# A change to a kernel

A Trainium2 kernel in raw Bass. Each change is traced through the code before it is run; then its result is given, and at the end why.

## The inputs

The reference program's inputs, by name, type and shape:

~~~text
L0_attn_x: float32 [2, 2048, 256]
L0_attn_Wq: float32 [256, 256]
L0_attn_bq: float32 [256]
L0_attn_Wk: float32 [256, 256]
L0_attn_bk: float32 [256]
L0_attn_Wv: float32 [256, 256]
L0_attn_bv: float32 [256]
L0_attn_Wo: float32 [256, 256]
L0_attn_bo: float32 [256]
L0_attn_rel_bias: float32 [32, 16]
L0_attn_W1: float32 [256, 256]
L0_attn_b1: float32 [256]
L0_attn_W2: float32 [256, 256]
L0_attn_b2: float32 [256]
L0_ffn_q_node_w: float32 [15, 256]
L0_ffn_q_node_b: float32 [15]
L0_ffn_q_w1: float32 [16, 256, 64]
L0_ffn_q_b1: float32 [16, 64]
L0_ffn_q_w2: float32 [16, 64, 256]
L0_ffn_q_b2: float32 [16, 256]
L0_ffn_k_node_w: float32 [15, 256]
L0_ffn_k_node_b: float32 [15]
L0_ffn_k_w1: float32 [16, 256, 64]
L0_ffn_k_b1: float32 [16, 64]
L0_ffn_k_w2: float32 [16, 64, 256]
L0_ffn_k_b2: float32 [16, 256]
L0_ffn_v_node_w: float32 [15, 256]
L0_ffn_v_node_b: float32 [15]
L0_ffn_v_w1: float32 [16, 256, 64]
L0_ffn_v_b1: float32 [16, 64]
L0_ffn_v_w2: float32 [16, 64, 256]
L0_ffn_v_b2: float32 [16, 256]
~~~

## The kernel

This version passes the check below. Parts that the changes do not touch are left out, as marked.

~~~python
from contextlib import ExitStack
import numpy as np
import concourse.bass as bass
from concourse import mybir
F32 = mybir.dt.float32
BF16 = mybir.dt.bfloat16
F32R = mybir.dt.float32r
I32 = mybir.dt.int32
ALU = mybir.AluOpType
ACT = mybir.ActivationFunctionType
AX_X = mybir.AxisListType.X
P = 128
B, S, D = 2, 2048, 256
N = B * S
C = D // P
TOK = 512
TILES = N // TOK
SUB = TOK // P
FF = 3
DEPTH, LEAF_W = 4, 64
LEAVES, NODES = 2 ** DEPTH, 2 ** DEPTH - 1
HID = LEAVES * LEAF_W
HC = HID // P
QT = S // P
SCALE = D ** -0.5
HEADS, DH = 16, 16
BLOCKS = B * HEADS
RC = D // DH
ROWS = P * RC
TERMS = 3
QKROWS = TERMS * DH
PARTS = 2
BUCKETS, TABLE = 32, 512
BIAS = 3
PASSES = [(0, 0), (1, 0), (0, 1)]
ORDER = (1, 2, 0)
GROUP = 4
SEG = N // P + LEAVES - 1
SEGS = -(-SEG // GROUP) * GROUP
REGION = N + P
NIBBLES = 6
PACKS = SEGS // NIBBLES
EPS = 1e-5
QK_SLOTS, QK_LOW, QK_ONES = 3, P // 2, P // 2 + 32
# ... lines 45 to 51 left out
def rows_of(dram, t):
    return dram[bass.ds(t * TOK, TOK), :].rearrange("(s p) d -> p s d", p=P)
def fff_project(nc, tag, sem, x_in, w, ident, slots, k1T, v0, xs_d, ys_d, fill):
    GT = N // P
    WB, XB, YB = 4, 3, 2
    W1C = LEAF_W + 1
    LA = C * W1C + 1
    LW = LA + D
    FL = FF * LEAVES
    NT = FF * SEG
    PAD = LEAVES // 2
    with ExitStack() as ctx:
        def sb(name, shape, dt=F32):
            return ctx.enter_context(nc.sbuf_tensor(f"{name}_{tag}", shape, dt))
        def ps(name, shape):
            return ctx.enter_context(nc.psum_tensor(f"{name}_{tag}", shape, F32))
        tri = sb("tri", [P, P], BF16)
        onesb = sb("onesb", [P, P], BF16)
        node_w = sb("node_w", [P, C, FF * NODES])
        node_b = sb("node_b", [FF * NODES, 1])
        path = sb("path", [P, FL], BF16)
# ... lines 73 to 79 stand in the diff
        mv = sb("mv", [P, 2, SUB, 2])
        std = sb("std", [P, 2, SUB])
# ... lines 82 to 88 stand in the diff
        whole = sb("whole", [P, 2, FL], I32)
        ends = sb("ends", [P, 2, FF, PAD + LEAVES])
# ... lines 91 to 109 left out
        h_ps = ps("h_ps", [P, 2, 512])
        y_ps = ps("y_ps", [P, 2, 512])
        x_loaded = [sem(f"x_loaded{k}") for k in range(4)]
        constants_in, constants_set, blank = sem("constants_in"), sem("constants_set"), sem("blank")
        ln_moments, ln_std, ln_rstd, xn_ready = (
            sem(n) for n in ("ln_moments", "ln_std", "ln_rstd", "xn_ready"))
        xT_made, xT_copied = sem("xT_made"), sem("xT_copied")
        routed, right_set, paths_made = sem("routed"), sem("right_set"), sem("paths_made")
        chosen, before_step = sem("chosen"), sem("before_step")
        ranked, rank_step, counted = sem("ranked"), sem("rank_step"), sem("counted")
        start_step, slot_step, list_step = sem("start_step"), sem("slot_step"), sem("list_step")
        listed, tiles_set = sem("listed"), sem("tiles_set")
        filled = [sem(f"filled{f}") for f in range(FF)]
# ... lines 123 to 130 left out
        y_stored = [sem(f"y_stored{k}") for k in range(YB)]
        loads = [(ident[:, :], w["ident"]), (node_w[:, :, :], w["node_w"]), (node_b[:, :], w["node_b"]),
                 (tri[:, :], w["tri"]), (path[:, :], w["path"]), (marks[:, :], w["marks"]),
                 (base[:, :, :], w["base"]), (base2[:, :], w["base2"]), (pack[:, :], w["pack"])]
# ... lines 135 to 140 stand in the diff
            i, j = n // SEG, n % SEG
            return ORDER[i], j, i * PER_F + j // GROUP
        def tiles_of(g):
            i, k = g // PER_F, g % PER_F
            return i * SEG + k * GROUP, min(GROUP, SEG - k * GROUP)
        def rows_out(g):
            first, count = tiles_of(g)
            at = first % SEG * P
            return ys_d[ORDER[g // PER_F]][at:at + count * P, :].rearrange("(s p) d -> p s d", p=P), count
        def loaded_by(g):
            return sum(tiles_of(k)[1] for k in range(g % XB, g + 1, XB))
        block = ctx.enter_context(nc.Block())
# ... lines 153 to 159 stand in the diff
                if j == 0:
                    sp.wait_ge(scattered[f], 16 * GT)
                    if fill:
                        sp.wait_ge(filled[f], 32)
                if g >= XB:
                    sp.wait_ge(turned, sum(tiles_of(g - XB)))
                sp.reg_load(at, row_at[0:1, f, j:j + GROUP])
                for k in range(count):
                    first = sp.snap(at[k], min_val=0, max_val=LEAVES * REGION - P)
                    sp.dma_start(xs[:, g % XB, k], xs_d[f][bass.ds(first, P), :]).then_inc(rows_loaded[g % XB], 16)
            def load_leaves(i, some):
                leaves = leaf_w[:, i % 2].rearrange("p (l k) -> p l k", k=LW)
                sp.dma_start(leaves[:, some, 0:LA], w["wa"][ORDER[i]][:, some, :]).then_inc(leaf_w_in[i], 16)
                sp.dma_start(leaves[0:W1C, some, LA:LW], w["wb"][ORDER[i]][:, some, :]).then_inc(leaf_w_in[i], 16)
            def store(g):
                dst, count = rows_out(g)
                sp.wait_ge(y_copied, sum(tiles_of(g)))
                sp.dma_start(dst, y[:, g % YB, 0:count]).then_inc(y_stored[g % YB], 16)
# ... lines 178 to 197 stand in the diff
                for g in range(XB):
                    load_rows(g, at)
                for g in range(GROUPS):
                    if g + XB < GROUPS:
                        load_rows(g + XB, at)
# ... lines 203 to 206 left out
            for k in range(YB):
                sp.wait_ge(y_stored[k], 16 * len(range(k, GROUPS, YB)))
        @block.gpsimd
        def _(pool):
# ... lines 211 to 230 left out
            for i, f in enumerate(ORDER[:2]):
                for k in range(YB):
                    pool.wait_ge(y_stored[k], 16 * len(range(k, (i + 1) * PER_F, YB)))
                for t in range(QT):
                    pool.wait_ge(turned, (i + 2) * SEG - 12 + t if i == 0 else 2 * SEG + 4 + 2 * t)
                    dst = k_rows[:, t * D:(t + 1) * D] if f == 1 else v0[:, t, 1, :].bitcast(F32)
                    pool.indirect_dma_start(dst, None, ys_d[f],
                                            bass.IndirectOffsetOnAxis(slots[:, f, t:t + 1], 0)).then_inc(early_rows, 16)
            pool.wait_ge(early_rows, 16 * 2 * QT)
# ... lines 240 to 246 stand in the diff
                dve.wait_ge(ln_moments, 2 * t + 1)
                if t >= 2:
                    dve.wait_ge(xn_ready, t - 1)
                for s in range(SUB):
                    last = nc.vector.bn_aggr(mv[:, t % 2, s, :], stats[:, s, :])
                last.then_inc(ln_moments, 1)
            def scales(t):
                dve.wait_ge(ln_std, t + 1)
                nc.vector.reciprocal(std[:, t % 2], std[:, t % 2]).then_inc(ln_rstd, 1)
                dve.wait_ge(ln_rstd, 2 * t + 1)
                nc.vector.scalar_tensor_tensor(shift[:, t % 2], mv[:, t % 2, :, 0], -1.0, std[:, t % 2],
                                               ALU.mult, ALU.mult).then_inc(ln_rstd, 1)
            def decide(t):
# ... lines 260 to 262 left out
                nc.vector.tensor_scalar(rightT[0:FF * NODES, t % 2], route_ps[0:FF * NODES, :], node_b[:, :], 0.0,
                                        ALU.add, ALU.is_ge).then_inc(right_set, 1)
            def choose(t):
                dve.wait_ge(paths_made, t + 1)
                nc.vector.tensor_scalar(sel[:, t * SUB * FF:(t + 1) * SUB * FF, :].rearrange("p g l -> p (g l)"),
# ... lines 268 to 282 stand in the diff
                nc.vector.tensor_tensor(rank_of[:, :, :], rank_ps[:, 0:SUB * FL].rearrange("p (g l) -> p g l", l=LEAVES),
                                        sel[:, t * SUB * FF:(t + 1) * SUB * FF, :], ALU.mult).then_inc(rank_step, 1)
                dve.wait_ge(rank_step, 3 * t + 1)
                own = rank[:, t * SUB * FF:(t + 1) * SUB * FF]
                nc.vector.tensor_reduce(own, rank_of[:, :, :], AX_X, ALU.add).then_inc(rank_step, 1)
                dve.wait_ge(rank_step, 3 * t + 2)
                nc.vector.tensor_copy(row_of[:, :, t * SUB:(t + 1) * SUB].rearrange("p f s -> p s f"),
                                      own.rearrange("p (s f) -> p s f", f=FF)).then_inc(rank_step, 1)
            def leaf_starts():
                dve.wait_ge(counted, 1)
                nc.vector.tensor_scalar(whole[:, 0], h_ps[:, 0, 0:FL], float(P - 1), None, ALU.add).then_inc(start_step, 1)
# ... lines 294 to 299 left out
                for k in range(DEPTH):
                    dve.wait_ge(start_step, 3 + k)
                    src, dst, by = ends[:, k % 2], ends[:, (k + 1) % 2], 2 ** k
# ... lines 303 to 310 left out
            def place_tokens(k, f):
                rows = sel[:, :, :].rearrange("p (t f) l -> p t f l", f=FF)[:, :, f, :]
                if k >= 1:
                    dve.wait_ge(slot_step, 3 * k)
                first = shifts[:, f:f + 1, :].broadcast_to([P, GT, LEAVES])
# ... lines 316 to 321 left out
            def list_tiles():
# ... lines 323 to 332 left out
                nc.vector.tensor_reduce(found[:, 1, :], begun[:, :, 1:1 + LEAVES], AX_X, ALU.add).then_inc(list_step, 1)
# ... lines 334 to 336 left out
                nc.vector.tensor_reduce(found[:, 0, :], owned[:, :, :], AX_X, ALU.add).then_inc(list_step, 1)
                dve.wait_ge(list_step, 6)
                nc.vector.tensor_tensor(found[:, 0, :], found[:, 0, :], mark[:, :], ALU.add).then_inc(list_step, 1)
                dve.wait_ge(listed, 1)
                nc.vector.tensor_copy(row_at[:, :, :].rearrange("p f s -> p (f s)"),
                                      route_ps[0:1, 0:FF * SEGS]).then_inc(tiles_set, 1)
# ... lines 343 to 366 stand in the diff
            list_tiles()
            def copy_w1(n, leaves):
# ... lines 369 to 375 left out
                at = dve.snap((packed >> j % NIBBLES * 4 & LEAVES - 1) * LW, min_val=0, max_val=(LEAVES - 1) * LW)
                if n >= WB:
                    dve.wait_ge(h_ready, n - WB + 1)
                nc.vector.tensor_copy(wa[:, n % WB], leaf_w[:, n // SEG % 2, bass.ds(at, LA)]).then_inc(w1_copied, 1)
# ... lines 380 to 397 left out
        def _(act):
            def deviations(t):
                act.wait_ge(ln_moments, 2 * t + 2)
                nc.scalar.activation(std[:, t % 2], mv[:, t % 2, :, 1], ACT.Sqrt, bias=eps[:, :]).then_inc(ln_std, 1)
            def normalise(t):
                act.wait_ge(ln_rstd, 2 * t + 2)
                for s in range(SUB):
                    row = xn[:, t * SUB + s, :]
                    last = nc.scalar.activation(row, row, ACT.Identity, bias=shift[:, t % 2, s:s + 1],
                                                scale=std[:, t % 2, s:s + 1])
                last.then_inc(xn_ready, 1)
            def copy_xT(t):
                act.wait_ge(xT_made, t + 1)
                if t >= 2:
                    act.wait_ge(routed, t - 1)
                nc.scalar.copy(xT[:, t % 2], (xT_ps, h_ps)[t % 2][:, :, :]).then_inc(xT_copied, 1)
# ... lines 414 to 418 left out
            def hidden(n):
                act.wait_ge(h_made, n + 1)
                if n >= 2:
                    act.wait_ge(y_made, n - 1)
# ... lines 423 to 436 stand in the diff
                hidden(n)
# ... lines 438 to 440 left out
        def _(pe):
            def transpose_x(t):
                pe.wait_ge(xn_ready, t + 1)
                if t >= 2:
                    pe.wait_ge(xT_copied, t - 1)
                transpose_tile(nc, xn[:, t * SUB:(t + 1) * SUB], (xT_ps, h_ps)[t % 2], ident).then_inc(xT_made, 1)
# ... lines 447 to 453 left out
            def paths(t):
                pe.wait_ge(right_set, t + 1)
                pe.wait_ge(chosen, t)
                for s in range(SUB):
                    last = nc.tensor.matmul(y_ps[:, 0, s * FL:(s + 1) * FL], rightT[:, t % 2, s * P:(s + 1) * P],
                                            path[:, :], start=True, stop=True)
# ... lines 460 to 474 stand in the diff
                    pe.wait_ge(rows_loaded[g % XB], 16 * loaded_by(g))
                if n >= 2:
                    pe.wait_ge(turn_copied, n - 1)
                for c in range(C):
                    last = nc.tensor.transpose(xT_ps[:, n % 2, c * P:(c + 1) * P],
                                               xs[:, g % XB, j % GROUP, c * P:(c + 1) * P], ident[:, :])
                last.then_inc(turned, 1)
            def list_tiles():
# ... lines 483 to 486 left out
                for f in range(FF):
                    at = FF * SEGS + f * PACKS
# ... lines 489 to 504 left out
            def second_layer(n, at):
# ... lines 506 to 510 left out
                nc.tensor.matmul(y_ps[:, n % 2, 0:D], h[:, n % 2], leaf_w[0:W1C, n // SEG % 2, bass.ds(at + LA, D)],
                                 start=True, stop=True).then_inc(y_made, 1)
# ... lines 513 to 529 stand in the diff
                pe.reg_load(leaves, leaves_at[0:1, :])
                turn(0)
                turn(1)
                for n in range(NT):
                    at = leaf_offset(n, leaves)
                    first_layer(n)
                    if n + 2 < NT:
                        turn(n + 2)
# ... lines 538 to 541 left out
def fff_attend(nc, tag, sem, x_in, ident, slots, k1T, v0, ys_d, x_out):
    STEPS = B * QT
    O_STEPS = 3
    KG = S // 512
    RR = 4
    EARLY = QT // 2
    FQ, FK, FV = 0, 1, 2
    with ExitStack() as ctx:
        def sb(name, shape, dt=F32):
            return ctx.enter_context(nc.sbuf_tensor(f"{name}_{tag}", shape, dt))
# ... lines 552 to 554 left out
        rows = sb("rows", [P, RR, D])
        qT = sb("qT", [P, 2, 2, C, P], F32R)
        x = sb("x", [P, 2, D])
        probs = sb("probs", [P, 2, S])
# ... lines 559 to 563 left out
        rinv = sb("rinv", [P, 1])
# ... lines 565 to 569 left out
        o_ps = ps("o_ps", [P, 512])
        turn_ps = ps("turn_ps", [P, 512])
        stored = sem("x_stored")
        v_gathered = ctx.enter_context(nc.semaphore(f"v_gathered_{tag}"))
        gathered = [ctx.enter_context(nc.semaphore(f"gathered{k}_{tag}")) for k in range(RR)]
        x_loaded = [sem("xr_loaded0"), sem("xr_loaded1")]
# ... lines 576 to 595 left out
        AHEAD = 1 + QT
# ... lines 597 to 601 left out
            def load_x(i):
                sp.dma_start(x[:, i % 2], x_in[i * P:(i + 1) * P, :]).then_inc(x_loaded[i % 2], 16)
# ... lines 604 to 794 left out
        for a, part in ((0, Q_PART[r]), (1, K_PART[r])):
# ... lines 796 to 798 left out
def head_project(nc, tag, x_in, w, y_d, parts_d, v_d, table_d, skew_d, stacks, scan_loaded, ones_set, finished):
    with ExitStack() as ctx:
        def sb(name, shape, dt=F32):
            return ctx.enter_context(nc.sbuf_tensor(f"{name}_{tag}", shape, dt))
# ... lines 803 to 806 left out
        XB, OB = 3, 4
        QK = 2 * C
        BANKS = QK + 2
# ... lines 810 to 816 left out
        eps = sb("eps", [P, 1])
# ... lines 818 to 825 left out
        parts = sb("parts", [P, 2, QK, PARTS, TOK], F32R)
# ... lines 827 to 835 left out
        x_loaded = [sem(f"x_loaded{k}") for k in range(XB)]
        ln_moments, ln_std, ln_scaled, y_ready = (sem(n) for n in ("ln_moments", "ln_std", "ln_scaled", "y_ready"))
# ... lines 838 to 848 left out
            def load_x(t):
                sp.dma_start(x[:, t % XB], rows_of(x_in, t)).then_inc(x_loaded[t % XB], 16)
# ... lines 851 to 897 left out
            def moments(t):
                dve.wait_ge(x_loaded[t % XB], 16 * (t // XB + 1))
                for s in range(SUB):
                    last = nc.vector.bn_stats(stats[:, s, :], x[:, t % XB, s, :])
                last.then_inc(ln_moments, 1)
                dve.wait_ge(ln_moments, 2 * t + 1)
                if t >= 2:
                    dve.wait_ge(y_ready, t - 1)
                for s in range(SUB):
                    last = nc.vector.bn_aggr(mv[:, t % 2, s, :], stats[:, s, :])
                last.then_inc(ln_moments, 1)
            def scales(t):
                dve.wait_ge(ln_std, t + 1)
                nc.vector.reciprocal(std[:, t % 2], std[:, t % 2]).then_inc(ln_scaled, 1)
                dve.wait_ge(ln_scaled, 2 * t + 1)
                nc.vector.scalar_tensor_tensor(shift[:, t % 2], mv[:, t % 2, :, 0], -1.0, std[:, t % 2],
                                               ALU.mult, ALU.mult).then_inc(ln_scaled, 1)
# ... lines 915 to 953 left out
            def deviations(t):
                act.wait_ge(ln_moments, 2 * t + 2)
                nc.scalar.activation(std[:, t % 2], mv[:, t % 2, :, 1], ACT.Sqrt, bias=eps[:, :]).then_inc(ln_std, 1)
            def normalise(t):
                act.wait_ge(ln_scaled, 2 * t + 2)
                if t >= 2:
                    act.wait_ge(yT_made, t - 1)
                    act.wait_ge(y_stored[t % 2], 16 * (t // 2))
                for s in range(SUB):
                    last = nc.scalar.activation(y[:, t % 2, s, :], x[:, t % XB, s, :], ACT.Identity,
                                                bias=shift[:, t % 2, s:s + 1], scale=std[:, t % 2, s:s + 1])
                last.then_inc(y_ready, 1)
# ... lines 966 to 1038 left out
def head_attend(nc, tag, stacks, scan_loaded, ones_set, parts_d, v_d, table_d, skew_d, pos_d, att_d):
    with ExitStack() as ctx:
        def sb(name, shape, dt=F32):
            return ctx.enter_context(nc.sbuf_tensor(f"{name}_{tag}", shape, dt))
# ... lines 1043 to 1046 left out
        SLOTS = QK_SLOTS
        COLS = 32
        LOW = QK_LOW
        KR = QKROWS + PARTS
        QG = ROWS // 512
        UNITS = 2 * BLOCKS
        UC = RC // 2
        PAIR = 2
        UNIT = RC * PAIR
        SCANS = UC * QG
        RING = 2 * SLOTS
        LEAD, LATE = 12, 2
        BANKS, TURNS = 4, 3
        QUADS = P // COLS
        HALF = 512 // 2
        W = B * DH
        POS_AT = LATE - 1
        qs, ks = stacks
        vflat = sb("vflat", [P, 2, D])
# ... lines 1066 to 1072 stand in the diff
        mT = sb("mT", [P, 2, 2 * PARTS * UC])
        oT = sb("oT", [P, RC, COLS])
        rinv = sb("rinv", [P, RC])
        onorm = sb("onorm", [P, D])
        att = sb("att", [P, D])
        band = sb("band", [P, SLOTS, 3, P])
        far = sb("far", [P, SLOTS, 2, P])
        vp = sb("vp", [P, SLOTS, RC, W])
# ... lines 1081 to 1088 left out
        s2_ps = ps("s2_ps", [P, TURNS, 512])
        s1_ps = ps("s1_ps", [P, BANKS, 512])
        o_ps = ps("o_ps", [P, 512])
# ... lines 1092 to 1094 left out
        v_loaded, pos_loaded, v_placed = [sem("v_loaded0"), sem("v_loaded1")], [sem("pos_loaded0"), sem("pos_loaded1")], sem("v_placed")
        s1_made, s1_free = sem("s1_made"), sem("s1_free")
        s2_made, s2_free = sem("s2_made"), sem("s2_free")
        max_step, mT_made, m_loaded = sem("max_step"), sem("mT_made"), sem("m_loaded")
        o_made, turn_step, fin_step = sem("o_made"), sem("turn_step"), sem("fin_step")
        sum_step, pos_stored = sem("sum_step"), [sem("pos_stored0"), sem("pos_stored1")]
        stored = sem("att_stored")
        LOADS = 2 * TERMS
        HEAD_LOADS = 3 + B
        MLOADS = QUADS * PARTS * 2
        MSTEPS = 3
        FSTEPS = 2
        BELOW_STEPS, ABOVE_STEPS = RC + 4, RC + 5
        SUMS = BELOW_STEPS + ABOVE_STEPS
        turn_of = {}
        for half in range(2):
            turn_of["pos", 0, half] = len(turn_of)
        for n in range(BLOCKS):
            for u in (2 * n, 2 * n + 1):
                for c in range(RC):
                    for g in range(PAIR):
                        turn_of["score", u, PAIR * c + g] = len(turn_of)
                    if c == POS_AT and u % 2 == 0 and n // 2 + 1 < HEADS:
# ... lines 1118 to 1126 stand in the diff
        def rows_in(dram, h, b):
            return rows(dram, 2 * h + b).rearrange("t (c d) -> (t c) d", d=DH).rearrange("(g p) d -> p g d", p=P)
# ... lines 1129 to 1131 left out
        def _(sp):
            def load_m(u):
                k = u // 2 % SLOTS
                sp.wait_ge(mT_made, u + 1)
# ... lines 1136 to 1145 stand in the diff
                k = h % SLOTS
                if h >= SKEWED:
# ... lines 1148 to 1153 left out
                for b in range(B):
                    sp.dma_start(vp[:, k, :, b * DH:(b + 1) * DH], rows_in(v_d, h, b)).then_inc(head_loaded[k], 16)
            def store_pos(h, half):
                sp.wait_ge(s2_free, turn_of["pos", h, half] + 1)
                groups = slice(half * RC // 2, (half + 1) * RC // 2)
                for b in range(B):
                    sp.dma_start(rows_in(pos_d, h, b)[:, groups], pos[:, half, groups, b * DH:(b + 1) * DH]).then_inc(
                        pos_stored[h % 2], 16)
# ... lines 1162 to 1164 left out
            load_qk(sp, parts_d, stacks, 1, LOW, score_loaded)
            load_head(1)
            load_head(2)
            load_m(0)
            for half in range(2):
                store_pos(0, half)
            for n in range(BLOCKS):
                if n > 0:
# ... lines 1173 to 1186 stand in the diff
                sp.wait_ge(pos_stored[k], 16 * 2 * B * HEADS // 2)
        @block.gpsimd
# ... lines 1189 to 1202 stand in the diff
                                        unit[:, :, :], ALU.mult).then_inc(v_placed, 1)
            def split(parts, whole, done):
                nc.gpsimd.tensor_copy(parts[0], whole).then_inc(sum_step, 1)
                pool.wait_ge(sum_step, done + 1)
                nc.gpsimd.tensor_tensor(parts[1], whole, parts[0].bitcast(F32), ALU.subtract).then_inc(sum_step, 1)
            def sums_of(h, which, out):
                k, done = h % SLOTS, SUMS * h + which * BELOW_STEPS
                order = (list(range(RC)), list(range(RC))[::-1])[which]
# ... lines 1211 to 1214 left out
                for i in range(1, RC):
                    pool.wait_ge(sum_step, done + i)
                    nc.gpsimd.tensor_tensor(out[:, order[i], :], out[:, order[i - 1], :], out[:, order[i], :],
                                            ALU.add).then_inc(sum_step, 1)
# ... lines 1219 to 1227 left out
            def prepare_above(h):
# ... lines 1229 to 1231 left out
                nc.gpsimd.tensor_tensor(distant[:, 2:RC - 2, :], below[:, 0:RC - 4, :], above[:, 4:RC, :],
                                        ALU.add).then_inc(sum_step, 1)
                nc.gpsimd.tensor_copy(distant[:, 0:2, :], above[:, 2:4, :]).then_inc(sum_step, 1)
                nc.gpsimd.tensor_copy(distant[:, RC - 2:RC, :], below[:, RC - 4:RC - 2, :]).then_inc(sum_step, 1)
                pool.wait_ge(sum_step, done + 3)
                split([distantp[:, k, part] for part in range(PARTS)], distant[:, :, :], done + 3)
# ... lines 1238 to 1255 stand in the diff
            nc.gpsimd.memset(vs[:, :, :, DH:DH + 1], 1.0).then_inc(constants_set, 1)
            nc.gpsimd.tensor_copy(onesr[:, :], unit[:, 0:P // DH, :].rearrange("p c d -> p (c d)")).then_inc(constants_set, 1)
# ... lines 1258 to 1267 left out
            for n in range(BLOCKS):
# ... lines 1269 to 1271 left out
                if n + 1 < BLOCKS:
# ... lines 1273 to 1276 left out
                if ahead < HEADS:
                    (prepare_below, prepare_above)[(n + 1) % 2](ahead)
# ... lines 1279 to 1292 stand in the diff
            def take_turn(turn):
                if turn >= TURNS:
                    pe.wait_ge(s2_free, turn + 1 - TURNS)
# ... lines 1296 to 1312 stand in the diff
            def positions(h, half):
                k = h % SLOTS
                full, mid = RC * W, RC * W // 2
                lo, hi = half * mid, (half + 1) * mid
                pe.wait_ge(sum_step, SUMS * (h + 1))
                out = take_turn(turn_of["pos", h, half])
                def add(weights, values, shift, start=False, stop=False):
                    first, end = max(lo, shift * W), min(hi, full + shift * W)
# ... lines 1321 to 1365 left out
        def _(dve):
            def scan_max(u, e):
                dve.wait_ge(s1_made, SCANS * u + e + 2)
                at = u % RING * SCANS + e
                nc.vector.reduce_max(mx[:, at:at + 2], s1_ps[:, e % BANKS:e % BANKS + 2, :], AX_X).then_inc(s1_free, 1)
            def max_parts(u, i):
                if i == 0:
                    dve.wait_ge(s1_free, SCANS // 2 * (u + 1))
                    at = u % RING * SCANS
# ... lines 1375 to 1413 left out
        def _(act):
            def copy_positions(h, half):
                turn = turn_of["pos", h, half]
                groups = slice(half * RC // 2, (half + 1) * RC // 2)
                act.wait_ge(s2_made, turn + 1)
                if h > 0:
                    act.wait_ge(pos_stored[(h - 1) % 2], 16 * 2 * B * ((h - 1) // 2 + 1))
                nc.scalar.copy(pos[:, half, groups, :].rearrange("p g w -> p (g w)"),
                               s2_ps[:, turn % TURNS, 0:RC * W // 2]).then_inc(s2_free, 1)
            for half in range(2):
                copy_positions(0, half)
            for u in range(UNITS):
                n = u // 2
                for i in range(UNIT):
# ... lines 1428 to 1436 stand in the diff
    with ExitStack() as ctx:
        def sb(name, shape, dt=F32):
            return ctx.enter_context(nc.sbuf_tensor(f"{name}_{tag}", shape, dt))
# ... lines 1440 to 1443 left out
        SLOTS, SKEW = 4, 2
# ... lines 1445 to 1450 left out
        bias = sb("bias", [BIAS, 2, D], BF16)
        ones, onesb = sb("ones", [1, BIAS]), sb("onesb", [BIAS, P], BF16)
        ident = sb("ident", [P, P])
        att, y = (sb(n, [P, SLOTS, SUB, D]) for n in ("att", "y"))
# ... lines 1455 to 1464 left out
        x_loaded = [sem("close_x0"), sem("close_x1")]
        turn_made, turn_copied, bias_step = sem("turn_made"), sem("turn_copied"), sem("bias_step")
        o_made, f_made, r_ready = sem("o_made"), sem("f_made"), sem("r_ready")
        ln_moments, ln_scale, normed_ready = sem("ln_moments"), sem("ln_scale"), sem("normed_ready")
        x_ready, stored = sem("x_ready"), [sem("close_out0"), sem("close_out1")]
# ... lines 1470 to 1490 left out
        def _(sp):
            def load_x(t):
                sp.dma_start(x[:, t % 2], rows_of(x_in, t)).then_inc(x_loaded[t % 2], 16)
            def load(t, which):
                dst, src = which
# ... lines 1496 to 1575 left out
            def deviations(norm):
                n = nth[norm]
                act.wait_ge(ln_moments, 2 * n + 2)
                nc.scalar.activation(std[:, n % 2], mv[:, n % 2, :, 1], ACT.Sqrt).then_inc(ln_scale, 1)
# ... lines 1580 to 1648 left out
            def moments(norm):
                n = nth[norm]
                dve.wait_ge(r_ready, n + 1)
                for s in range(SUB):
                    last = nc.vector.bn_stats(stats[:, s, :], r[:, n % 3, s, :])
                last.then_inc(ln_moments, 1)
                dve.wait_ge(ln_moments, 2 * n + 1)
                if n >= 2:
                    dve.wait_ge(normed_ready, n - 1)
                for s in range(SUB):
                    last = nc.vector.bn_aggr(mv[:, n % 2, s, :], stats[:, s, :])
                last.then_inc(ln_moments, 1)
            def scales(norm):
                n = nth[norm]
                dve.wait_ge(ln_scale, 3 * n + 1)
                nc.vector.reciprocal(std[:, n % 2], std[:, n % 2]).then_inc(ln_scale, 1)
                dve.wait_ge(ln_scale, 3 * n + 2)
                nc.vector.scalar_tensor_tensor(shift[:, n % 2], mv[:, n % 2, :, 0], -1.0, std[:, n % 2],
                                               ALU.mult, ALU.mult).then_inc(ln_scale, 1)
# ... lines 1668 to 1698 left out
def macaron_kernel(nc, x, w, out):
    def dram(name, shape, dt=F32):
        return nc.dram_tensor(name, shape, dt).ap()
    x1, x2 = dram("x1_d", [N, D]), dram("x2_d", [N, D])
    xs_d = [dram(f"xs{f}_d", [LEAVES * REGION, D]) for f in range(FF)]
    ys_d = [dram(f"ys{f}_d", [SEG * P, D]) for f in range(FF)]
    y_d, vh_d, pos_d, att_d = (dram(n, [N, D]) for n in ("y_d", "vh_d", "pos_d", "att_d"))
    parts_d = dram("parts_d", [2, PARTS, C, P, N])
    table_d, skew_d = dram("table_d", [HEADS, TABLE]), dram("skew_d", [HEADS, P, TABLE])
    with ExitStack() as ctx:
# ... lines 1709 to 1714 left out
        def feed_forward(which, x_in, x_out):
            with ExitStack() as both:
                ident = both.enter_context(nc.sbuf_tensor(f"ident_{which}", [P, P], F32))
                k1T = both.enter_context(nc.sbuf_tensor(f"k1T_{which}", [P, 2, C, S], F32R))
                v0 = both.enter_context(nc.sbuf_tensor(f"v0_{which}", [P, QT, 2, D], F32R))
# ... lines 1720 to 1722 left out
        with ExitStack() as heads:
            stacks = [heads.enter_context(nc.sbuf_tensor(n, [P, QK_SLOTS, RC, P], F32R)) for n in ("qs_ha", "ks_ha")]
# ... lines 1725 to 1765 left out
    heads = np.arange(LEAVES, dtype=np.float32)
# ... lines 1767 to 1800 left out
~~~

## The check

Each version is built for the chip and then run in the instruction-level simulator with its race detector on. The run must end, and the outputs must be finite and agree with the reference within bounds. A version can fail by a data race, a semaphore race, a deadlock, NaN or inf, wrong values, a read of memory that it has not written, or a refusal by the build. The simulator fills memory that was never written with NaN and refuses most reads of bytes that still belong to an earlier tile. The race detector takes semaphore waits and drains, with what follows from them, as order. Queue order serves between TensorE's matmuls and transposes, except in the row-tile case below; on another engine it does not order a compute instruction's write after an earlier compute instruction's read, whatever the distance. It also counts as data races, when nothing orders them, two engines on one PSUM bank and 32-partition quadrant, reads included; two matmuls from different row tiles of one tiling mode into one bank and quadrant; and two Pool instructions in which different Q7 cores both read or both write the same 16 partitions, the cores being counted from each operand's start partition. A wait on an engine's compute instruction covers its earlier compute instructions. Most reads of SBUF or PSUM bytes last written under another tensor's name are refused, padding included.

## Change 1, to the kernel above

~~~diff
--- before.py
+++ after.py
@@ -73,7 +73,7 @@
         marks = sb("marks", [SEGS, 1])
         base = sb("base", [P, FF, LEAVES])
         base2 = sb("base2", [2, SUB * FL], BF16)
-        eps = sb("eps", [P, 1])
+        eps, warm = sb("eps", [P, 1]), sb("warm", [P, 1])
         xn = sb("xn", [P, GT, D])
         xT = sb("xT", [P, 2, C, TOK])
         stats = sb("stats", [P, SUB, 6])
@@ -82,7 +82,7 @@
         shift = sb("shift", [P, 2, SUB])
         rightT = sb("rightT", [P, 2, TOK], BF16)
         sel = sb("sel", [P, GT * FF, LEAVES], BF16)
-        before = sb("before", [P, 2, SUB, FL], BF16)
+        earlier = sb("earlier", [P, 2, SUB * FL], BF16)
         rank_of = sb("rank_of", [P, SUB * FF, LEAVES])
         rank = sb("rank", [P, GT * FF])
         row_of = sb("row_of", [P, FF, GT], I32)
@@ -135,6 +135,8 @@
         ALL_IN = 16 * len(loads)
         PER_F = -(-SEG // GROUP)
         GROUPS = FF * PER_F
+        AHEAD = 3
+        X_PART = [0, 1, 2, 2, 3, 3, 3, 3]
         PIECES = 8
         LEAF_LOADS = [32, 32, 32 * PIECES]
         def place(n):
@@ -153,7 +155,7 @@
         @block.sync
         def _(sp):
             def load_x(t):
-                sp.dma_start(xn[:, t * SUB:(t + 1) * SUB, :], rows_of(x_in, t)).then_inc(x_loaded[t % 4], 16)
+                sp.dma_start(xn[:, t * SUB:(t + 1) * SUB, :], rows_of(x_in, t)).then_inc(x_loaded[X_PART[t]], 16)
             def load_rows(g, at):
                 f = ORDER[g // PER_F]
                 j, count = tiles_of(g)[0] % SEG, tiles_of(g)[1]
@@ -178,20 +180,22 @@
             load_x(0)
             for dst, src in loads:
                 sp.dma_start(dst, src).then_inc(constants_in, 16)
-            for t in range(1, 4):
+            for t in range(1, TILES):
                 load_x(t)
-            for t in range(4, TILES):
-                sp.wait_ge(ln_moments, 2 * (t - 4) + 1)
-                load_x(t)
+            def fill_heads(f):
+                zeros = y[:, :, :, :].rearrange("p k s d -> p (k s) d")
+                heads = xs_d[f].rearrange("(l r) d -> r l d", l=LEAVES)[0:P]
+                for half in range(2):
+                    sp.dma_start(heads[:, half * YB * GROUP:(half + 1) * YB * GROUP, :], zeros).then_inc(filled[f], 16)
+            load_leaves(0, slice(0, LEAVES))
             if fill:
                 sp.wait_ge(blank, 1)
-                zeros = y[:, :, :, :].rearrange("p k s d -> p (k s) d")
-                for f in ORDER:
-                    heads = xs_d[f].rearrange("(l r) d -> r l d", l=LEAVES)[0:P]
-                    for half in range(2):
-                        sp.dma_start(heads[:, half * YB * GROUP:(half + 1) * YB * GROUP, :], zeros).then_inc(filled[f], 16)
-            for i in range(2):
-                load_leaves(i, slice(0, LEAVES))
+                for i, f in enumerate(ORDER):
+                    if i > 0:
+                        sp.wait_ge(chosen, 2 * i)
+                    fill_heads(f)
+            sp.wait_ge(chosen, 6)
+            load_leaves(1, slice(0, LEAVES))
             sp.wait_ge(tiles_set, 1)
             with ExitStack() as held:
                 at = [held.enter_context(sp.register(f"row{k}_{tag}")) for k in range(GROUP)]
@@ -240,7 +244,7 @@
         @block.vector
         def _(dve):
             def moments(t):
-                dve.wait_ge(x_loaded[t % 4], 16 * (t // 4 + 1))
+                dve.wait_ge(x_loaded[X_PART[t]], 16 * X_PART.count(X_PART[t]))
                 for s in range(SUB):
                     last = nc.vector.bn_stats(stats[:, s, :], xn[:, t * SUB + s, :])
                 last.then_inc(ln_moments, 1)
@@ -268,15 +272,11 @@
                                         y_ps[:, 0, 0:SUB * FL], 0.0, None, ALU.is_ge).then_inc(chosen, 1)
             def accumulate(t):
                 dve.wait_ge(chosen, t + 1)
-                for k in range(SUB):
-                    dst = before[:, t % 2, k + 1] if k + 1 < SUB else before[:, (t + 1) % 2, 0]
-                    dve.wait_ge(before_step, SUB * t + k)
-                    if k == 0 and t >= 2:
-                        dve.wait_ge(ranked, t - 1)
-                    if k + 1 == SUB and t >= 1:
-                        dve.wait_ge(ranked, t)
-                    group = sel[:, (t * SUB + k) * FF:(t * SUB + k + 1) * FF, :].rearrange("p f l -> p (f l)")
-                    nc.vector.tensor_tensor(dst, before[:, t % 2, k], group, ALU.add).then_inc(before_step, 1)
+                if t >= 1:
+                    dve.wait_ge(before_step, t)
+                    dve.wait_ge(ranked, t)
+                group = sel[:, t * SUB * FF:(t + 1) * SUB * FF, :].rearrange("p g l -> p (g l)")
+                nc.vector.tensor_tensor(earlier[:, (t + 1) % 2], earlier[:, t % 2], group, ALU.add).then_inc(before_step, 1)
             def own_rank(t):
                 dve.wait_ge(ranked, t + 1)
                 dve.wait_ge(rank_step, 3 * t)
@@ -343,24 +343,28 @@
                 nc.vector.tensor_copy(leaves_at[:, :], route_ps[0:1, FF * SEGS:FF * (SEGS + PACKS)]).then_inc(tiles_set, 1)
             nc.vector.memset(onesb[:, :], 1.0)
             nc.vector.memset(rightT[:, :, :], 1.0)
-            nc.vector.memset(before[:, 0, 0], 0.0)
+            nc.vector.memset(earlier[:, 0], 0.0)
             nc.vector.memset(begun[:, :, :], 1.0)
             nc.vector.memset(ends[:, :, :, :], 0.0)
             nc.vector.memset(eps[:, :], EPS).then_inc(constants_set, 1)
             dve.wait_ge(constants_set, 1)
-            for t in range(2):
+            for t in range(AHEAD):
                 moments(t)
                 scales(t)
             dve.wait_ge(constants_in, ALL_IN)
             for t in range(TILES):
-                if t + 2 < TILES:
-                    moments(t + 2)
-                    scales(t + 2)
-                if t >= 1:
-                    own_rank(t - 1)
                 decide(t)
+                if 0 < t < TILES - AHEAD:
+                    moments(t + AHEAD)
                 choose(t)
                 accumulate(t)
+                if t == 0:
+                    own_rank(0)
+                    moments(AHEAD)
+                if t + AHEAD < TILES:
+                    scales(t + AHEAD)
+                if t >= 2:
+                    own_rank(t - 1)
             own_rank(TILES - 1)
             dve.wait_ge(rank_step, 3 * TILES)
             leaf_starts()
@@ -423,14 +427,18 @@
                 nc.scalar.activation(h[:, n % 2], h_ps[0:W1C, n % 2, 0:P], ACT.Relu,
                                      bias=wa[0:W1C, n % WB, LA - 1:LA]).then_inc(h_ready, 1)
             act.wait_ge(constants_set, 1)
-            for t in range(2):
+            nc.scalar.activation(warm[:, :], eps[:, :], ACT.Sqrt, bias=eps[:, :])
+            for t in range(AHEAD):
                 deviations(t)
                 normalise(t)
+                if t == 0:
+                    copy_xT(0)
             for t in range(TILES):
-                copy_xT(t)
-                if t + 2 < TILES:
-                    deviations(t + 2)
-                    normalise(t + 2)
+                if t + 1 < TILES:
+                    copy_xT(t + 1)
+                if t + AHEAD < TILES:
+                    deviations(t + AHEAD)
+                    normalise(t + AHEAD)
             copy_turned(0)
             copy_turned(1)
             for n in range(NT):
@@ -460,15 +468,22 @@
                 last.then_inc(paths_made, 1)
             def ranks(t):
                 pe.wait_ge(chosen, t + 1)
-                pe.wait_ge(before_step, SUB * t + SUB - 1)
                 if t >= 1:
+                    pe.wait_ge(before_step, t)
                     pe.wait_ge(rank_step, 3 * t - 2)
                 out = rank_ps[:, 0:SUB * FL]
+                group = sel[:, t * SUB * FF:(t + 1) * SUB * FF, :].rearrange("p g l -> p (g l)")
                 nc.tensor.matmul(out, onesb[0:2, :], base2[:, :], start=True, stop=False)
-                nc.tensor.matmul(out, tri[:, :], sel[:, t * SUB * FF:(t + 1) * SUB * FF, :].rearrange("p g l -> p (g l)"),
+                if t >= 1:
+                    for s in range(SUB):
+                        add_to(out, earlier[:, t % 2, s * FL:(s + 1) * FL], 0)
+                for s in range(SUB - 1):
+                    add_to(out, group[:, s * FL:(s + 1) * FL], s + 1)
+                nc.tensor.matmul(out, tri[:, :], group, start=False, stop=True).then_inc(ranked, 1)
+            def add_to(out, counts, first):
+                each = counts.rearrange("p (o l) -> p o l", o=1).broadcast_to([P, SUB - first, FL])
+                nc.tensor.matmul(out[:, first * FL:SUB * FL].rearrange("p (s l) -> p s l", l=FL), onesb[:, :], each,
                                  start=False, stop=False)
-                nc.tensor.matmul(out, onesb[:, :], before[:, t % 2].rearrange("p s l -> p (s l)"),
-                                 start=False, stop=True).then_inc(ranked, 1)
             def turn(n):
                 _, j, g = place(n)
                 if j % GROUP == 0:
@@ -513,17 +528,26 @@
             pe.wait_ge(constants_in, ALL_IN)
             pe.wait_ge(constants_set, 1)
             transpose_x(0)
-            transpose_x(1)
             for t in range(TILES):
                 scores(t)
-                if t >= 1:
+                if t == 0:
+                    transpose_x(1)
+                if t >= 2:
                     ranks(t - 1)
-                if t + 2 < TILES:
-                    transpose_x(t + 2)
+                    if t + 2 < TILES:
+                        transpose_x(t + 2)
                 paths(t)
+                if t == 0:
+                    ranks(0)
+                    transpose_x(2)
+                if t == 1:
+                    transpose_x(3)
             ranks(TILES - 1)
-            pe.wait_ge(before_step, SUB * TILES)
-            nc.tensor.matmul(h_ps[:, 0, 0:FL], onesb[:, :], before[:, TILES % 2, 0], start=True, stop=True).then_inc(counted, 1)
+            pe.wait_ge(before_step, TILES)
+            for s in range(SUB):
+                last = nc.tensor.matmul(h_ps[:, 0, 0:FL], onesb[:, :], earlier[:, TILES % 2, s * FL:(s + 1) * FL],
+                                        start=(s == 0), stop=(s == SUB - 1))
+            last.then_inc(counted, 1)
             list_tiles()
             with ExitStack() as held:
                 leaves = [held.enter_context(pe.register(f"leaf{k}_{tag}")) for k in range(FF * PACKS)]
@@ -1066,7 +1090,7 @@
         vs = sb("vs", [P, SLOTS, RC, COLS])
         unit = sb("unit", [P, RC, DH])
         posn = sb("posn", [P, 2, D])
-        probs = sb("probs", [P, LATE + 1, QUADS, HALF])
+        probs = sb("probs", [P, LATE + 1, UC, P])
         mx = sb("mx", [P, RING * SCANS])
         nmax = sb("nmax", [P, UC])
         mparts = sb("mparts", [P, 2, PARTS, UC], F32R)
@@ -1118,9 +1142,8 @@
                         turn_of["pos", n // 2 + 1, n % 2] = len(turn_of)
         def scores_done(n):
             return turn_of["score", 2 * n + 1, UNIT - 1] + 1
-        def chunk_of(u, e):
-            k = e // QG
-            return k % QUADS * QUADS + u % 2 * 2 + k // QUADS
+        def half_of(u):
+            return slice(u % 2 * UC, (u % 2 + 1) * UC)
         def rows(dram, n):
             at = (n % 2 * HEADS + n // 2) * P
             return dram[at:at + P, :]
@@ -1136,10 +1159,9 @@
                 for i in range(QUADS):
                     for part in range(PARTS):
                         row = LOW + QKROWS + part
-                        for b in range(2):
-                            at = i * COLS + part * UC + b * QUADS
-                            chunks = qs[row:row + 1, k, u % 2 * 2 + b::QUADS, i * COLS:(i + 1) * COLS]
-                            sp.dma_start(chunks.bitcast(F32), mT[at:at + QUADS, u % 2, :]).then_inc(m_loaded, 16)
+                        at = i * COLS + part * UC
+                        sp.dma_start(qs[row:row + 1, k, half_of(u), i * COLS:(i + 1) * COLS].bitcast(F32),
+                                     mT[at:at + UC, u % 2, :]).then_inc(m_loaded, 16)
             def skew(h):
                 sp.dma_start(skew_d[h], table_d[h:h + 1, :].broadcast_to([P, TABLE])).then_inc(skewed, 16)
             def load_head(h):
@@ -1173,14 +1195,15 @@
                     sp.wait_ge(s2_made, scores_done(n - 1))
                 if n + 2 < BLOCKS:
                     load_qk(sp, parts_d, stacks, n + 2, 0, scan_loaded)
+                if n // 2 + 1 < HEADS:
+                    store_pos(n // 2 + 1, n % 2)
+                load_m(2 * n + 1)
+                if n + 2 < BLOCKS:
                     load_qk(sp, parts_d, stacks, n + 2, LOW, score_loaded)
                 if n % 2 == 0 and n // 2 + SLOTS < HEADS:
                     load_head(n // 2 + SLOTS)
                     if n // 2 + SLOTS + 1 < HEADS:
                         skew(n // 2 + SLOTS + 1)
-                if n // 2 + 1 < HEADS:
-                    store_pos(n // 2 + 1, n % 2)
-                load_m(2 * n + 1)
                 if n + 1 < BLOCKS:
                     load_m(2 * n + 2)
             for k in range(2):
@@ -1189,14 +1212,9 @@
         def _(pool):
             def load_v(n):
                 pool.dma_start(vflat[:, n % 2], rows(v_d, n)).then_inc(v_loaded[n % 2], 16)
-            def quads(dram, n):
-                parts = rows(dram, n).rearrange("(j q) e -> q j e", q=COLS)
-                return [parts[:, :, g * 64:(g + 1) * 64] for g in range(QUADS)]
             def load_pos(n):
                 pool.wait_ge(pos_stored[n // 2 % 2], 16 * 2 * B * (n // 4 + 1))
-                for g, src in enumerate(quads(pos_d, n)):
-                    pool.dma_start(posn[g * COLS:(g + 1) * COLS, n % 2].rearrange("q (j e) -> q j e", j=QUADS),
-                                   src).then_inc(pos_loaded[n % 2], 16)
+                pool.dma_start(posn[:, n % 2], rows(pos_d, n)).then_inc(pos_loaded[n % 2], 16)
             def place_v(n):
                 pool.wait_ge(v_loaded[n % 2], 16 * (n // 2 + 1))
                 nc.gpsimd.tensor_tensor(vs[:, n % SLOTS, :, 0:DH], vflat[:, n % 2].rearrange("p (c d) -> p c d", d=DH),
@@ -1238,18 +1256,16 @@
             def finish(n):
                 k = n % 2
                 pool.wait_ge(turn_step, 2 * n + 2)
-                rs = rinv[:, :].rearrange("p (c j o) -> p c j o", j=QUADS, o=1).broadcast_to([P, QUADS, QUADS, DH])
-                nc.gpsimd.tensor_tensor(onorm[:, :].rearrange("p (j c d) -> p c j d", c=QUADS, d=DH),
-                                        oT[:, :, 0:DH].rearrange("p (c j) d -> p c j d", j=QUADS), rs,
+                rs = rinv[:, :].rearrange("p (c o) -> p c o", o=1).broadcast_to([P, RC, DH])
+                nc.gpsimd.tensor_tensor(onorm[:, :].rearrange("p (c d) -> p c d", d=DH), oT[:, :, 0:DH], rs,
                                         ALU.mult).then_inc(fin_step, 1)
                 pool.wait_ge(fin_step, FSTEPS * n + 1)
-                pool.wait_ge(pos_loaded[k], 16 * QUADS * (n // 2 + 1))
+                pool.wait_ge(pos_loaded[k], 16 * (n // 2 + 1))
                 if n > 0:
-                    pool.wait_ge(stored, 16 * QUADS * n)
+                    pool.wait_ge(stored, 16 * n)
                 nc.gpsimd.tensor_tensor(att[:, :], onorm[:, :], posn[:, k, :], ALU.add).then_inc(fin_step, 1)
                 pool.wait_ge(fin_step, FSTEPS * (n + 1))
-                for g, dst in enumerate(quads(att_d, n)):
-                    pool.dma_start(dst, att[g * COLS:(g + 1) * COLS].rearrange("q (j e) -> q j e", j=QUADS)).then_inc(stored, 16)
+                pool.dma_start(rows(att_d, n), att[:, :]).then_inc(stored, 16)
             nc.gpsimd.memset(unit[:, :, :], 1.0).then_inc(constants_set, 1)
             nc.gpsimd.memset(vs[:, :, :, DH:COLS], 0.0).then_inc(constants_set, 1)
             pool.wait_ge(constants_set, 2)
@@ -1279,14 +1295,14 @@
                 finish(n)
                 if n + 1 < BLOCKS:
                     load_pos(n + 1)
-            pool.wait_ge(stored, 16 * QUADS * BLOCKS)
+            pool.wait_ge(stored, 16 * BLOCKS)
         @block.tensor
         def _(pe):
             def scan(u, e):
                 count, k = SCANS * u + e, u // 2 % SLOTS
                 if e % 2 == 0 and count >= BANKS:
                     pe.wait_ge(s1_free, (count - BANKS) // 2 + 1)
-                c, g = chunk_of(u, e), e % QG
+                c, g = u % 2 * UC + e // QG, e % QG
                 nc.tensor.matmul(s1_ps[:, e % BANKS, :], qs[0:QKROWS, k, c, :],
                                  ks[0:QKROWS, k, g * 4:(g + 1) * 4, :].rearrange("p c t -> p (c t)"),
                                  start=True, stop=True).then_inc(s1_made, 1)
@@ -1296,17 +1312,17 @@
                 return s2_ps[:, turn % TURNS, :]
             def score(u, c, g):
                 out = take_turn(turn_of["score", u, PAIR * c + g])
-                k, first = u // 2 % SLOTS, u % 2 * 2
-                queries = qs[LOW:LOW + KR, k].rearrange("p (j c) t -> p j (c t)", c=QUADS)[
-                    :, 2 * g:2 * g + 2, first * P:(first + 2) * P]
-                nc.tensor.matmul(out.rearrange("p (j t) -> p j t", j=2), ks[LOW:LOW + KR, k, c, :], queries,
+                k, first = u // 2 % SLOTS, u % 2 * UC + 4 * g
+                nc.tensor.matmul(out, ks[LOW:LOW + KR, k, c, :],
+                                 qs[LOW:LOW + KR, k, first:first + 4, :].rearrange("p c t -> p (c t)"),
                                  start=True, stop=True).then_inc(s2_made, 1)
             def products(u, c):
                 pe.wait_ge(s2_free, turn_of["score", u, PAIR * c + PAIR - 1] + 1)
                 at = u % 2 * HALF
                 for i in range(QUADS):
-                    last = nc.tensor.matmul(o_ps[i * COLS:(i + 1) * COLS, at:at + HALF], vs[:, u // 2 % SLOTS, c, :],
-                                            probs[:, (RC * u + c) % (LATE + 1), i, :],
+                    out = o_ps[i * COLS:(i + 1) * COLS, at:at + HALF].rearrange("p (c t) -> p c t", t=COLS)
+                    last = nc.tensor.matmul(out, vs[:, u // 2 % SLOTS, c, :],
+                                            probs[:, (RC * u + c) % (LATE + 1), :, i * COLS:(i + 1) * COLS],
                                             start=(c == 0), stop=(c == RC - 1), tile_position=(0, i * COLS))
                 if c == RC - 1 and u % 2 == 1:
                     last.then_inc(o_made, 1)
@@ -1428,9 +1444,8 @@
                     c, g = i // PAIR, i % PAIR
                     turn = turn_of["score", u, i]
                     act.wait_ge(s2_made, turn + 1)
-                    nc.scalar.activation(probs[:, (RC * u + c) % (LATE + 1), 2 * g:2 * g + 2, :],
-                                         s2_ps[:, turn % TURNS, :].rearrange("p (j t) -> p j t", j=2),
-                                         ACT.Exp).then_inc(s2_free, 1)
+                    nc.scalar.activation(probs[:, (RC * u + c) % (LATE + 1), 4 * g:4 * g + 4, :].rearrange("p c t -> p (c t)"),
+                                         s2_ps[:, turn % TURNS, :], ACT.Exp).then_inc(s2_free, 1)
                     if c == POS_AT and g == PAIR - 1 and u % 2 == 0 and n // 2 + 1 < HEADS:
                         copy_positions(n // 2 + 1, n % 2)
 def head_close(nc, tag, w, att_d, y_d, x_in, x_out):
~~~

### Trace

1. Hunks in order.
 - `warm` tile `[P, 1]` added; `before` becomes `earlier` `[P, 2, SUB * FL]`, the same size.
 - `AHEAD = 3` and `X_PART` added; `load_x` and `moments` move from `x_loaded[t % 4]` to `x_loaded[X_PART[t]]`.
 - SP issues all x loads without `ln_moments` waits; the fills wait on `chosen`; `load_leaves(1)` comes after `chosen` 6.
 - `accumulate` makes one add per tile; the DVE, ACT and PE tile loops are reordered; `ranks` uses `add_to`; the count sums four matmuls into `h_ps[:, 0]`.
 - head_attend: `probs` is reshaped; `chunk_of` becomes `half_of`; `load_m` loses its `b` loop; `load_m(2n+1)` moves ahead of the score `load_qk`; the `quads` DMAs become single ones; `finish`, `scan`, `score`, `products` and the exp are re-indexed.

2. x loads. `X_PART = [0, 1, 2, 2, 3, 3, 3, 3]`, and the wait is `16 * X_PART.count(...)`: 16, 16, 32, 64. Could a partial count pass early? The Trainium skill (DMA page) says that only the full increment shows landed data; each wait here asks for the total of everything on its semaphore. `xn` has a slot per tile, so the removed `ln_moments` waits protected only the semaphore sharing. Closed.

3. `stats`, `mv`, `std`. Is `stats` overwritten while `bn_aggr` still reads it? `moments(4)` at t=1 follows `scales(3)` at t=0, which waits for `ln_std` 4. ACT raises that after `ln_moments` 8, which is `bn_aggr` of tile 3. The same chain holds for tiles 5, 6 and 7, since t runs 1 to 4 and `moments(3)` is called at t=0. `mv[t % 2]` is rewritten only after `xn_ready` reaches t-1, which follows `scales(t-2)`. `warm` reads `eps` after `constants_set` 1, and no printed line reads `warm`.

4. The three tile loops, run for a cycle.
 - t=0: PE runs transpose 0, scores 0, transpose 1, paths 0, ranks 0, transpose 2. ACT's `copy_xT(0)` sits after `normalise(0)` and needs only transpose 0. DVE runs decide 0, choose 0, accumulate 0, own_rank 0 (`ranked` 1), moments 3, scales 3; ACT reaches `deviations(3)` after `copy_xT(1)`, which needs transpose 1.
 - t=2: PE runs scores 2, ranks 1 (`chosen` 2, `before_step` 1, `rank_step` 1), transpose 4 (`xn_ready` 5, after `scales(4)` at t=1), paths 2. DVE's `choose(2)` needs nothing later.
 - t=7: scores 7, ranks 6, paths 7, ranks 7; DVE ends with `own_rank(7)`. No cycle appears.

5. `earlier`. Tile t reads slot t % 2 and writes the other. `accumulate(2)` writes slot 1, which `ranks(1)` reads; `ranked` 2 orders that, and `before_step` 2 orders it after `accumulate(1)`'s read. `ranks(0)` skips the zero slot. Arithmetic: each of the four groups of earlier tiles is broadcast to all four columns, and group s of this tile goes to columns s+1 to 3, so ranks are kept. Entries are at most 8, exact in bf16. The final slot is `TILES % 2` = 0, written by `accumulate(7)`, with `before_step` 8 awaited. Only the first matmul of each group has `start=True`, as the Trainium skill (PSUM page) asks. Closed.

6. Fills. Does SP hold up what `chosen` depends on? All x loads and constants are issued before `wait_ge(blank, 1)` and the `chosen` 2, 4 and 6 waits, and `moments` needs only those loads. Each fill still raises its `filled[f]` by 32. Leaf loads keep their count per `i`. Closed.

7. Attention indexing. `probs` holds 8 x 128 = 1024 elements per slot, as 4 x 256 did. `score` takes chunks `u % 2 * 8 + 4g` to `+3`; the exp writes `4g:4g+4`; `products` takes 32 columns of all 8 chunks into 256 columns. `scan` takes chunk `u % 2 * 8 + e // 4`, and mT row `part * 8 + chunk` lands in `half_of(u)`. Each output block of 32 columns is one chunk, so `oT[:, c]` goes to columns `c * 16` in `onorm`. These agree.

8. Counts of the merged DMAs. `load_pos` issues one DMA and `finish` waits for `16 * (n // 2 + 1)`. The store waits are `16 * n` and `16 * BLOCKS`. These were changed together.

9. `load_m` count. Before: `for i in range(QUADS)`, `for part in range(PARTS)`, `for b in range(2)`, which is 4 x 2 x 2 = 16 DMAs, each `.then_inc(m_loaded, 16)`, so 256 per unit. The printed constant is `MLOADS = QUADS * PARTS * 2` = 16, exactly that number. After: the `b` loop is gone, so 4 x 2 = 8 DMAs and 128 per unit. Does the diff change `MLOADS`? No hunk covers its line, so it stays 16. The waiting line on `m_loaded` is left out; it stands outside the hunks, so it is unchanged.

10. Could that wait still be met? Every DMA shares the one semaphore `m_loaded`, so a wait that covered all of unit u in the passing code had to ask for 256(u+1). Unit 0's scores therefore ask for 256, while `load_m(0)` gives 128. Could `load_m(1)` supply the other 128? At n=0 SP first runs `store_pos(1, 0)`, whose first line waits `s2_free` for `turn_of["pos", 1, 0] + 1`. That turn is placed after c = `POS_AT` = 1 of unit 0's score turns, and ACT frees it only after unit 0's first exps. Those need unit 0's scores, which wait for `m_loaded` 256. SP never reaches `load_m(1)`, so PE, ACT and SP wait on each other for ever.

11. Without that order it would still stop: the 64 units give 64 x 128 = 8192, against 64 x 256 = 16384 for the last unit.

12. SP reorder. `load_qk` for the score half now follows `load_m(2n+1)`, which waits for `mT_made` 2n+2. Scans of block n+1 need only the low half, loaded ahead. No second fault shows.

13. Weighing: the feed-forward changes close by their waits, and the attention re-indexing agrees. The halved increments against an unchanged `MLOADS` stop unit 0 on every schedule. The one reservation is that the waiting line is not printed. The forecast is a hang in head_attend, before any output is written.

Verdict before the run: it deadlocks (chance of passing: 4 in 100).

### Result

The version deadlocked.

~~~text
DeadlockException: Deadlock detected!
simulate(): machine quiescent with 22 timeline(s) still parked — deadlock:
  core 0 I-14924: parked on SemWait { wait: SyncWait { sync_type: semaphore, id: 213, ant_name: Some("s2_free_ha"), wait_mode: sem_ge_imm, wait_value: Some(7), wait_reg: None }, receive_overhead_ns: 0 }
  core 0 I-16311: parked on SemWait { wait: SyncWait { sync_type: semaphore, id: 218, ant_name: Some("turn_step_ha"), wait_mode: sem_ge_imm, wait_value: Some(2), wait_reg: None }, receive_overhead_ns: 35 }
  core 0 I-17929: parked on SemWait { wait: SyncWait { sync_type: semaphore, id: 216, ant_name: Some("m_loaded_ha"), wait_mode: sem_ge_imm, wait_value: Some(256), wait_reg: None }, receive_overhead_ns: 12 }
  core 0 I-30777: parked on SemWait { wait: SyncWait { sync_type: semaphore, id: 210, ant_name: Some("s1_made_ha"), wait_mode: sem_ge_imm, wait_value: Some(58), wait_reg: None }, receive_overhead_ns: 7 }
[cut]
~~~

## Trying a fix

Steps 9 and 10 found this fault. The message's `m_loaded_ha` wait for 256 is unit 0's, against the 128 that `load_m(0)` now gives; `s2_free_ha` at 7 is likely `store_pos(1, 0)`. `MLOADS` must become 4 x 2 = 8, the number of DMAs left.

~~~diff
--- before.py
+++ after.py
@@ -1126,5 +1126,5 @@
         LOADS = 2 * TERMS
         HEAD_LOADS = 3 + B
-        MLOADS = QUADS * PARTS * 2
+        MLOADS = QUADS * PARTS
         MSTEPS = 3
         FSTEPS = 2
~~~

With `MLOADS` 8, unit u likely waits for 128(u+1), which `load_m` supplies, so the first scores can start. Any other use of `MLOADS` is left out and should scale alike. The remaining risk is a second fault behind the hang: the left-out `oT`, `rinv` and max lines must match the new chunk order, and the moved score `load_qk` has not yet run past unit 0. Chance of passing: 85 in 100.

The patched version passed the check.

The run confirms that `MLOADS` = 8 closes the hang and that nothing hidden behind it fails the check; the patched version was not run on a chip. The patch cures the fault, adds no order, and gives up no printed part of the change. How the left-out wait uses `MLOADS` was a guess, which the pass bears out. No hunk was tested alone.

## Why change 1 failed

A wait that covers one more unit's loads has to ask for 16 more for each DMA that the unit issues. A smaller count does not show that all of them have landed; a larger one has to draw on a later unit's loads, which here stand behind the wait. Before the change the `for b in range(2)` loop supplied the factor 2 in `MLOADS`; the change dropped the loop and kept the factor. A chip, not run, would hang too: the increments never come, and the Trainium skill (page on debugging hangs) lists unsatisfiable semaphore waits as a cause.

The trace in hindsight. Step 9 decided the case, and step 10 followed SP to the line where it stops. Recounted, 64 units, 8192 and 16384 in step 11 agree.

Steps 9 and 10 inferred the left-out wait on `m_loaded` from the passing code's count; the message's value settles that. In step 12 the printed `scan` shows that it reads only rows `0:QKROWS`, the low half; that this half is loaded in time rests partly on left-out lines, `load_qk` and the wait on `scan_loaded` among them. Step 1 is loose on the fills: the first waits only on `blank`, and the second and third wait on `chosen` too. The verdict does not turn on it. The patched version keeps that reordering, the feed-forward changes of steps 2 to 6 and the re-indexing of step 7, and it passes. The trace named no second fault, and none showed.

To carry over. When a change merges or splits the DMAs that feed one semaphore, recount increments per unit and compare them with every constant the waits are built from, including constants the diff does not touch.
